# A change to a kernel

A Trainium2 kernel in raw Bass. Each change is traced through the code before it is run; then its result is given, and at the end why.

## The inputs

The reference program's inputs, by name, type and shape:

~~~text
x: float32 [2708, 256]
adj: float32 [2708, 2708]
L0_gnn_weight: float32 [256, 256]
L0_gnn_weight_u: float32 [4, 64, 1]
L0_gnn_weight_v: float32 [4, 64, 1]
L0_gnn_bias: float32 [1, 256]
L0_gnn_proj_w: float32 [256, 256]
L0_gnn_proj_b: float32 [256]
L0_ffn_gate_w: float32 [256, 16]
L0_ffn_gate_b: float32 [16]
L0_ffn_w1: float32 [16, 256, 512]
L0_ffn_b1: float32 [16, 512]
L0_ffn_w2: float32 [16, 512, 256]
L0_ffn_b2: float32 [16, 256]
L0_ffn_gamma: float32 [256]
L0_ffn_beta: float32 [256]
L1_gnn_Wqkv: float32 [256, 768]
L1_gnn_bqkv: float32 [768]
L1_gnn_Wout: float32 [256, 256]
L1_gnn_bout: float32 [256]
L1_gnn_graph_bias: float32 [1, 1, 1]
L1_ffn_ln_w: float32 [256]
L1_ffn_ln_b: float32 [256]
L1_ffn_W: float32 [256, 256]
L1_ffn_b: float32 [256]
~~~

## The kernel

This version passes the check below. Parts that the changes do not touch are left out, as marked.

~~~python
from contextlib import ExitStack
import concourse.bass as bass
from concourse import mybir
ALU = mybir.AluOpType
ACT = mybir.ActivationFunctionType
AX = mybir.AxisListType
F32 = mybir.dt.float32
F16 = mybir.dt.float16
BF16 = mybir.dt.bfloat16
U32 = mybir.dt.uint32
I32 = mybir.dt.int32
P = 128
N = 2708
D = 256
KD = D // P
# ... lines 16 to 20 left out
NPAIR = NT // 2
BATCHES = [(a, min(a + 3, NPAIR)) for a in range(0, NPAIR, 3)]
GRP = 4
NG = -(-NT // GRP)
E, F, TOPK = 16, 512, 2
FB = F // P
# ... lines 27 to 37 left out
class Phase:
# ... lines 39 to 49 left out
    def sb(self, name, shape, dt=F32):
        return self.ctx.enter_context(self.nc.sbuf_tensor(f"{self.name}_{name}", shape, dt))
# ... lines 52 to 56 left out
    def sems(self, names):
        return [self.sem(n) for n in names.split()]
# ... lines 59 to 62 left out
def bcast_rows(ap, rows):
    return ap.rearrange("(a d) -> a d", a=1).to_broadcast([rows, ap.shape[0]])
# ... lines 65 to 75 left out
def inverse_deviation(pool, mom, rs, neg_half, s0, s1, chain, base, out=None):
# ... lines 77 to 95 left out
def slot_moments(dve, x, st, mom, stats, folded, moments, arrived=None):
# ... lines 97 to 109 left out
def layer0_prepare(nc, io, keep):
    X, V, F2S, FP, ROWS, SEL, HSEL, IDB, ident, neg_half = (
        keep[n] for n in ("X", "V", "F2S", "FP", "ROWS", "SEL", "HSEL", "IDB", "ident", "neg_half"))
    with Phase(nc, "p0") as ph:
# ... lines 114 to 119 left out
        bias = ph.sb("bias", [P, 3, D])
# ... lines 121 to 130 left out
        xt = ph.sb("xt", [P, 2, KD, P])
# ... lines 132 to 140 left out
        xn_done, turned, xt_done, v_mm, p_mm, v_out, biased, x_out = (
# ... lines 142 to 354 left out
LB = 3
# ... lines 356 to 358 left out
TB = 3
HPAIR = H // 2
BANKS = [g % TB for g in range(NG)]
def layer0_attention(nc, io, keep):
    X, V, F2S, FP, ROWS, SEL, HSEL, IDB, ident, neg_half, adj, adj_in = (
        keep[n] for n in ("X", "V", "F2S", "FP", "ROWS", "SEL", "HSEL", "IDB", "ident", "neg_half", "ADJ0", "adj_in"))
    scales = keep["GW"]
    with Phase(nc, "a0") as ph:
# ... lines 367 to 371 left out
        lg = ph.sb("lg", [P, LB, N])
# ... lines 373 to 384 left out
        turned, copied = (ph.sems(" ".join(f"{n}{k}" for k in range(TB))) for n in ("turned", "copied"))
        (leaky_done, heads_in, ot_done, back, den_ok, rec_done, heads_out, x_stats, x_folded, x_moments,
         x_pchain) = ph.sems(
# ... lines 388 to 412 left out
        def copies(eng, copy, unit, groups):
            i, b, h = unit
            for g in groups:
                j, end = group(g)
                eng.wait_ge(turned[BANKS[g]], uses(unit, g))
# ... lines 418 to 454 left out
        def _(act):
# ... lines 456 to 467 left out
            def rows_of(unit):
# ... lines 469 to 472 left out
                for k in range(H):
                    act.activation(ROWS[0:3 * H, b, k, :], FP[F2ROW:F2ROW + 3 * H, bass.ds((i * 2 + b) * P, P)],
                                   ACT.Identity, scale=HSEL[F2ROW:F2ROW + 3 * H, k:k + 1]).then_inc(rows_done[b], 1)
# ... lines 476 to 498 left out
        def _(dve):
            def leaky(unit, c):
# ... lines 501 to 503 left out
                if c == 0 and unit.later(-LB):
                    dve.wait_ge(turned[BANKS[NG - 1]], uses(unit.later(-LB), NG - 1))
                dve.wait_ge(fo_done[s], number)
                dve.scalar_tensor_tensor(lg[:, unit.turn, c0:c0 + cn], f1s[:, h, c0:c0 + cn], F2S[:, bass.ds(i * 2 + b, 1), h],
                                         fo[:, s, 0:cn], ALU.add, ALU.max).then_inc(leaky_done, 1)
# ... lines 509 to 582 left out
        def _(pe):
# ... lines 584 to 599 left out
            def turn(unit, groups):
                i, b, h = unit
                pe.wait_ge(exp_done[h], tiles(unit))
                for g in groups:
# ... lines 604 to 610 left out
                    mm.then_inc(turned[BANKS[g]], 1)
# ... lines 612 to 625 left out
            def turn_back(unit):
                pe.wait_ge(ot_done, pairs(unit))
                pe.transpose(po[:, P:2 * P], ot[:, :], ident[:, :]).then_inc(back, 1)
# ... lines 629 to 667 left out
def layer1_prepare(nc, io, keep, layer1):
    X, V, ident, neg_half = (keep[n] for n in ("X", "V", "ident", "neg_half"))
    QT, KH, KL = (layer1[n] for n in ("QT", "KH", "KL"))
    W2 = 2 * P
    with Phase(nc, "p1") as ph:
# ... lines 673 to 680 left out
        xt = ph.sb("xt", [P, 2, KD, W2])
# ... lines 682 to 687 left out
        (w_in, b_in, scaled, kept0, kept, stats, moments, inv, pchain, folded, masked,
         turned, xt_done, qk_mm, full_done, high_done, low_done, placed, last_placed) = ph.sems(
            "w_in b_in scaled kept0 kept stats moments inv pchain folded masked "
            "turned xt_done qk_mm full_done high_done low_done placed last_placed")
        xn_done, v_mm, v_out = (ph.sems(f"{n}0 {n}1") for n in "xn_done v_mm v_out".split())
# ... lines 693 to 695 left out
        def _(sp):
# ... lines 697 to 700 left out
            sp.dma_start(bv[:, :], bcast_rows(io["L1_gnn_bqkv"][2 * D:3 * D], P)).then_inc(b_in, 16)
            first_adj(sp, io, layer1["ADJ1"], layer1["adj_in"])
        @block.gpsimd
        def _(pool):
# ... lines 705 to 708 left out
            for t in range(NT):
                i, b = divmod(t, 2)
                slot_deviation(pool, t, mom, rs, neg_half, moments, pchain, inv)
                if i >= 2:
                    pool.wait_ge(turned, i - 1)
                standard_rows(pool, xn[:, t % 4:t % 4 + 1, :], X[:, t:t + 1, :], rs, t).then_inc(xn_done[b], 1)
        @block.vector
        def _(dve):
# ... lines 717 to 719 left out
            def values(i, b):
                dve.wait_ge(v_mm[b], i + 1)
                dve.tensor_tensor(V[:, i * 2 + b, :, 0:HD], pv[:, b, 0:D].rearrange("p (h o) -> p h o", h=H),
                                  bv[:, :].rearrange("p (h o) -> p h o", h=H), ALU.add).then_inc(v_out[b], 1)
# ... lines 724 to 754 left out
        def _(act):
            act.wait_ge(w_in, 16)
            act.activation(wqkv[:, :, 0:D], wqkv[:, :, 0:D], ACT.Identity, scale=HD ** -0.5).then_inc(scaled, 1)
            act.wait_ge(b_in, 32)
            act.activation(bqk[:, 0, :], bqk[:, 0, :], ACT.Identity, scale=HD ** -0.5).then_inc(scaled, 1)
            act.wait_ge(scaled, 2)
            def turned_out(i):
                act.wait_ge(turned, i + 1)
                if i >= 2:
                    act.wait_ge(v_mm[1], i - 1)
                act.copy(xt[:, i % 2, :, :], pt[:, i % 2, :, :]).then_inc(xt_done, 1)
            def full_out(i):
# ... lines 767 to 769 left out
                for j in range(2):
                    for g in range(HPAIR):
                        act.activation(full[:, i % 2, j, g, :], pqk[:, i % 2, j, g, :], ACT.Identity,
                                       bias=bqk[:, j, g:g + 1]).then_inc(full_done, 1)
# ... lines 774 to 783 left out
        def _(pe):
            pe.wait_ge(w_in, 16)
            pe.wait_ge(scaled, 1)
            def turn(i):
                if i >= 2:
                    pe.wait_ge(xt_done, i - 1)
# ... lines 790 to 794 left out
                mm.then_inc(turned, 1)
            def product(i):
                pe.wait_ge(xt_done, i + 1)
# ... lines 798 to 845 left out
def layer1_attention(nc, io, keep, layer1):
    X, V, ident = keep["X"], keep["V"], keep["ident"]
    QT, KH, KL, adj, adj_in = (layer1[n] for n in ("QT", "KH", "KL", "ADJ1", "adj_in"))
    with Phase(nc, "a1") as ph:
        off = ph.sb("off", [P, N])
        gb = ph.sb("gb", [P, 1])
# ... lines 852 to 864 left out
        off_done, scaled_adj, bias_done, qk_done, biased = (
            ph.sems(f"{n}0 {n}1") for n in "off_done scaled_adj bias_done qk_done biased".split())
        neg_max, exp_done = (ph.sems(" ".join(f"{n}{h}" for h in range(H))) for n in ("neg_max", "exp_done"))
        masked = [ph.sems(" ".join(f"masked{h}{c}" for c in range(NC))) for h in range(H)]
        turned, copied = (ph.sems(" ".join(f"{n}{k}" for k in range(TB))) for n in ("turned", "copied"))
        summed, rec_done, spread_done, heads_in, heads_out, gb_in, w_in = ph.sems(
# ... lines 871 to 880 left out
        def copy_group(eng, copy, i, b, group):
            _, hp, s, c, g = group
            j, end = chunk_groups(c)[g]
            eng.wait_ge(turned[bank(group)], uses(i, b, group))
# ... lines 885 to 887 left out
        def _(sp):
# ... lines 889 to 891 left out
            sp.dma_start(bout[:, :], bcast_rows(io["L1_gnn_bout"], P)).then_inc(w_in, 16)
# ... lines 893 to 901 left out
        def _(pool):
            def bias(i, b):
# ... lines 904 to 906 left out
                pool.tensor_tensor(adj[:, b, :], adj[:, b, :], off[:, :], ALU.add).then_inc(bias_done[b], 1)
            def residual(i, b):
                xs = X[:, bass.ds(i * 2 + b, 1), :]
                pool.tensor_tensor(xs, xs, bout[:, :].rearrange("p (a d) -> p a d", a=1),
                                   ALU.add).then_inc(biased[b], 1)
            for b in range(2):
                bias(0, b)
# ... lines 914 to 916 left out
            with pool.Fori(1, NPAIR) as i:
                for b in range(2):
                    bias(i, b)
                    residual(i, b)
        @block.scalar
        def _(act):
            def exp_part(unit, c):
# ... lines 924 to 927 left out
                act.activation(sc[:, h, c0:c0 + cn], sc[:, h, c0:c0 + cn], ACT.Exp, bias=mx[:, h, NC:NC + 1],
                               accum_out=den[:, h, c:c + 1]).then_inc(exp_done[h], 1)
            def pair(i, b, hp):
                ahead = [(unit, c) for k in (2, 3) if (unit := later((i, b, 2 * hp), k)) for c in range(NC)]
                for c in range(NC):
                    for s in range(2):
                        copy_group(act, act.copy, i, b, ("turn", hp, s, c, 0))
                        if c == NC - 1 and s == 1:
                            shares = ("shares", hp)
                            act.wait_ge(turned[bank(shares)], uses(i, b, shares))
# ... lines 938 to 947 left out
        def _(dve):
            def score(unit, c):
# ... lines 950 to 953 left out
                if before:
                    read = ("turn", h // 2, h % 2, c, len(chunk_groups(c)) - 1)
                    dve.wait_ge(turned[bank(read)], uses(before[0], before[1], read))
# ... lines 957 to 960 left out
                dve.tensor_tensor_reduce(sc[:, h, c0:c0 + cn], qk[:, s, 0:cn], adj[:, b, c0:c0 + cn], 1.0,
                                         -BIG, ALU.add, ALU.max, mx[:, h, c:c + 1]).then_inc(masked[h][c], 1)
# ... lines 963 to 975 left out
            def scale_tile(i, b):
                dve.wait_ge(off_done[b], i + 1)
                dve.tensor_scalar(adj[:, b, :], adj[:, b, :], gb[:, :], None, ALU.mult).then_inc(scaled_adj[b], 1)
            def reciprocals(i, b, hp):
# ... lines 980 to 982 left out
                dve.tensor_reduce(tot[:, 0, two], den[:, two, :], AX.X, ALU.add).then_inc(summed, 1)
# ... lines 984 to 986 left out
                dve.tensor_copy(spread[:, :, :], tot[:, 1, two].rearrange("p (h a) -> p h a", a=1)
                                .to_broadcast([P, 2, HD])).then_inc(spread_done, 1)
# ... lines 989 to 993 left out
            def project(i, b, k):
                dve.wait_ge(turned[k], uses(*later((i, b, 0), H)[:2], ("project",)) if later((i, b, 0), H)
# ... lines 996 to 998 left out
                dve.tensor_tensor(xs, tp[:, k:k + 1, 0:D], xs, ALU.add).then_inc(copied[k], 1)
            def pair(i, b, hp):
                unit = (i, b, 2 * hp)
                ahead = [(u, c) for k in (3, 4) if (u := later(unit, k)) for c in range(NC)]
                for c in range(NC):
# ... lines 1004 to 1009 left out
                    if c == 1:
                        if hp == 0 and later(unit, -H):
                            project(*later(unit, -H)[:2], bank(("project",)))
                        elif hp == 0:
                            dve.wait_ge(turned[bank(("project",))], uses(i, b, ("project",)))
# ... lines 1015 to 1034 left out
        def _(pe):
# ... lines 1036 to 1056 left out
            def turn(i, b, hp, s, c):
                h = 2 * hp + s
                pe.wait_ge(exp_done[h], i * (2 * NC) + (b * NC + c + 1))
                for g, (j0, end) in enumerate(chunk_groups(c)):
                    group = ("turn", hp, s, c, g)
                    free_bank(i, b, group)
                    for j in range(j0, end):
                        col = min(j * P, LAST)
                        mm = pe.transpose(tp[:, bank(group), (j - j0) * P:(j - j0 + 1) * P],
                                          sc[:, h, col:col + P], ident[:, :])
                    mm.then_inc(turned[bank(group)], 1)
            def shares(i, b, hp):
# ... lines 1069 to 1071 left out
                pe.transpose(tp[:, bank(group), 0:P], spread[:, :, :].rearrange("p h o -> p (h o)"),
                             ident[:, :]).then_inc(turned[bank(group)], 1)
# ... lines 1074 to 1087 left out
            def project(i, b, k):
# ... lines 1089 to 1092 left out
                mm.then_inc(turned[k], 1)
            def pair(i, b, hp):
                unit = (i, b, 2 * hp)
                ahead = [(u, c) for k in (3, 4) if (u := later(unit, k)) for c in range(NC)]
                for c in range(NC):
# ... lines 1098 to 1100 left out
                    if c == 1 and hp == 0:
# ... lines 1102 to 1104 left out
                        else:
                            pe.transpose(tp[:, bank(("project",)), 0:P], ident[:, :], ident[:, :]
                                         ).then_inc(turned[bank(("project",))], 1)
# ... lines 1108 to 1119 left out
                    scores((0, 0, h), c)
            over_blocks(pe, pair)
            weighted(NPAIR - 1, 1, HPAIR - 1, NC - 1)
            pe.wait_ge(copied[0], 2 * ROUNDS * NPAIR)
            project(NPAIR - 1, 1, 0)
def moe_route(nc, io, keep, moe):
    X, ident, neg_half = (keep[n] for n in ("X", "ident", "neg_half"))
    XF, SLOT, TE = (moe[n] for n in ("XF", "SLOT", "TE"))
    GW = scales = keep["GW"]
    NA = TOPK * NT
    NQ = NA // 4
# ... lines 1131 to 1137 stand in the diff
        before = ph.sb("before", [P, P])
        kept = ph.sb("kept", [P, 1])
        ie = ph.sb("ie", [P, E])
        add_e = ph.sb("add_e", [P, NT])
        steps = ph.sb("steps", [E, NT])
        tiles_i = ph.sb("tiles_i", [E, XTILES])
        rows_i = ph.sb("rows_i", [P, P])
        starts_i = ph.sb("starts_i", [P, XTILES])
        hi = ph.sb("hi", [P, TOPK, NT])
        lo = ph.sb("lo", [P, TOPK, NT])
        above = ph.sb("above", [NA, NA])
# ... lines 1149 to 1152 left out
        xt = ph.sb("xt", [P, 2, 2, KD, P])
        lg = ph.sb("lg", [P, 2, NT, E])
        rank = ph.sb("rank", [P, NA, E])
        eq, cand = rank[:, 0:NT, :], rank[:, NT:NA, :]
# ... lines 1157 to 1162 left out
        cm = lg[0:NA, :, :, :].rearrange("j k t e -> j (k t) e")
# ... lines 1164 to 1168 left out
        past = ph.sb("past", [E, XTILES])
        base = ph.sb("base", [P, E])
        posf = ph.sb("posf", [P, 3, NA])
        in_tile = ph.sb("in_tile", [P, 2, NQ, XTILES], BF16)
        named = ph.sb("named", [P, 2, NQ, 2, XTILES], BF16)
        in_row = ph.sb("in_row", [P, 2, NQ, P], BF16)
        slot = xt[:, 0, :, :, :].rearrange("p r k c -> p (r k c)")[:, 0:3 * XTILES].rearrange("p (a x) -> p a x", a=3)
        spare = ph.sb("spare", [P, XTILES])
        tef = ph.sb("tef", [1, XTILES])
        pt = ph.ps("pt", [P, 2, 512])
        pg = ph.ps("pg", [P, 2, 512])
# ... lines 1180 to 1199 stand in the diff
                sp.dma_start(moe["W2"][:, e, :, :], io["L0_ffn_w2"][e, :, :].rearrange("(k p) f -> p k f", p=P)
                             ).then_inc(moe["w_in"], 16)
            sp.wait_ge(zero_ok, 1)
            sp.dma_start(keep["XD"][0:1, :], zero[:, :]).then_inc(stored, 16)
            for k, (a, end) in enumerate(BATCHES):
                s0, s1 = 2 * a, min(2 * end, NT - 1)
                sp.wait_ge(xf_even, end)
                sp.wait_ge(xf_odd, end)
                sp.dma_start(keep["XD"][1 + P * s0:1 + P * s1, :].rearrange("(t p) d -> p t d", p=P),
                             XF[:, s0:s1, :]).then_inc(stored, 16)
# ... lines 1210 to 1212 left out
        def _(pool):
# ... lines 1214 to 1217 left out
            for t in range(0, NT, 2):
                standard_rows(pool, XF[:, t:t + 1, :], X[:, t:t + 1, :], scales, t).then_inc(xf_even, 1)
                if t == 0:
                    pool.wait_ge(moments, 1)
                    inverse_deviation(pool, mom, rs, neg_half, 0, 1, pchain, 0, scales[:, :, NT - 1:NT]).then_inc(inv, 1)
            pool.memset(ones[:, :], 1.0).then_inc(ones_ok, 1)
            pool.memset(before[:, :], 1.0).then_inc(ones_ok, 1)
            pool.memset(kept[:, :], 1.0).then_inc(ones_ok, 1)
            pool.memset(above[:, :], 1.0).then_inc(ones_ok, 1)
            pool.memset(under[:, 0, :], float(P)).then_inc(ones_ok, 1)
            pool.memset(under[:, 1, :], 1.0).then_inc(ones_ok, 1)
            pool.memset(add_e[:, :], float(E)).then_inc(ones_ok, 1)
            pool.wait_ge(ones_ok, 7)
            pool.affine_select(out=before[:, :], in_=before[:, :], compare_op=ALU.is_gt, fill=0.0, base=0,
                               pattern=[[1, P]], channel_multiplier=-1).then_inc(consts, 1)
            pool.affine_select(out=above[:, :], in_=above[:, :], compare_op=ALU.is_gt, fill=0.0, base=0,
                               pattern=[[1, NA]], channel_multiplier=-1).then_inc(consts, 1)
            pool.affine_select(out=under[:, 0, :], in_=under[:, 0, :], compare_op=ALU.is_gt, fill=0.0, base=0,
                               pattern=[[1, E]], channel_multiplier=-1).then_inc(consts, 1)
            pool.affine_select(out=under[:, 1, :], in_=under[:, 1, :], compare_op=ALU.is_ge, fill=0.0, base=0,
                               pattern=[[1, E]], channel_multiplier=-1).then_inc(consts, 1)
            pool.affine_select(out=add_e[:, NT - 1:NT], in_=add_e[:, NT - 1:NT], compare_op=ALU.is_ge,
                               fill=float(4 * E), base=-OVER, pattern=[[0, 1]], channel_multiplier=1).then_inc(consts, 1)
            pool.affine_select(out=kept[:, :], in_=kept[:, :], compare_op=ALU.is_ge, fill=0.0, base=-OVER,
                               pattern=[[0, 1]], channel_multiplier=1).then_inc(consts, 1)
            iota(ie[:, :], [[1, E]]).then_inc(consts, 1)
            iota(steps[:, :], [[P, NT]]).then_inc(consts, 1)
            iota(tiles_i[:, :], [[1, XTILES]]).then_inc(consts, 1)
            iota(rows_i[:, :], [[1, P]]).then_inc(consts, 1)
            iota(starts_i[:, :], [[P, XTILES]]).then_inc(consts, 1)
            iota(spare[:, :], [[P, XTILES]], base=1 + TOPK * N, partition=1).then_inc(consts, 1)
            for k in range(TOPK):
                iota(hi[:, k, 0:NT - 1], [[P, NT - 1]], base=k * P * (NT - 1)).then_inc(consts, 1)
# ... lines 1251 to 1257 stand in the diff
                xs = X[:, bass.ds(t, 1), :]
# ... lines 1259 to 1265 stand in the diff
                if i >= 2:
                    pe.wait_ge(xt_done[i % 2], i // 2)
                for r in range(2):
                    for k in range(KD):
                        mm = pe.transpose(pt[:, i % 2, (r * KD + k) * P:(r * KD + k + 1) * P],
                                          XF[:, 2 * i + r, k * P:(k + 1) * P], ident[:, :])
                mm.then_inc(turned[i % 2], 1)
# ... lines 1273 to 1289 stand in the diff
            for e in range(E):
                mm = pe.matmul(pc[0:NA, e:e + 1], chosen[:, :, e], ones[:, 0:1], start=True, stop=True)
            mm.then_inc(counted, 1)
            for k in range(TOPK):
                pe.matmul(pr[:, k, 0:NT * E], before[:, :], pick[:, k, :, :].rearrange("p t e -> p (t e)"),
                          start=True, stop=False)
            pe.wait_ge(cnt_ok, 1)
            pe.matmul(pg[0:E, 0, 0:1], cnt[:, :], ones[0:NA, 0:1], start=True, stop=True).then_inc(summed, 1)
            pe.wait_ge(cm_ok, 1)
            for k in range(TOPK):
                mm = pe.matmul(pr[:, k, 0:NT * E], ones[0:NA, :],
# ... lines 1301 to 1303 left out
            pe.matmul(pg[:, 1, 0:E], ones[0:E, :], rise[:, :], start=True, stop=True).then_inc(based, 1)
            pe.matmul(pt[0:E, 0, 0:1], under[:, 1, :], til[:, :], start=True, stop=True).then_inc(ended, 1)
            for q in range(4):
                if q == 3:
                    pe.wait_ge(past_ok, 1)
                    pe.matmul(pt[0:1, 1, 0:XTILES], ones[0:E, 0:1], past[:, :], start=True,
                              stop=True).then_inc(expert_mm, 1)
                pe.wait_ge(row_ok, q + 1)
                pe.wait_ge(named_ok, 2 * q + 2)
                for j in range(NQ):
                    mm = pe.matmul(pn[:, 0:2 * XTILES], in_row[:, q % 2, j, :],
                                   named[:, q % 2, j, :, :].rearrange("p r x -> p (r x)"),
                                   start=(q + j == 0), stop=(q == 3 and j == NQ - 1))
# ... lines 1317 to 1325 stand in the diff
            act.copy(slot[:, 0, :], pn[:, XTILES:2 * XTILES]).then_inc(lo_out, 1)
        @block.vector
        def _(dve):
            dve.bn_stats(st[:, 0, :], X[:, NT - 1, :]).then_inc(stats, 1)
            standard_rows(dve, XF[:, 1:2, :], X[:, 1:2, :], scales, 1).then_inc(xf_odd, 1)
            dve.wait_ge(stats, 1)
            row_moments(dve, st, mom, 0, 1, folded, 0).then_inc(moments, 1)
            for t in range(3, NT, 2):
# ... lines 1334 to 1346 stand in the diff
            n = [0]
            def link(ins):
                n[0] += 1
                ins.then_inc(chain, 1)
                dve.wait_ge(chain, n[0])
            def over_experts(ap):
                return ap.rearrange("p (t a) -> p t a", a=1).to_broadcast([P, NT, E])
            ie_all = ie[:, :].rearrange("p (a e) -> p a e", a=1).to_broadcast([P, NT, E])
            for k in range(TOPK):
                dve.tensor_scalar(hi[:, k, NT - 1:NT], hi[:, k, NT - 1:NT], kept[:, :], None, ALU.mult)
                link(dve.tensor_scalar(lo[:, k, NT - 1:NT], lo[:, k, NT - 1:NT], kept[:, :], None, ALU.mult))
            for k in range(TOPK):
                link(dve.tensor_reduce(top[:, k, :], lg[:, k, :, :], AX.X, ALU.max))
                link(dve.tensor_tensor(eq, lg[:, k, :, :], over_experts(top[:, k, :]), ALU.is_equal))
                link(dve.scalar_tensor_tensor(cand, eq, -float(E), ie_all, ALU.mult, ALU.add))
                link(dve.tensor_reduce(idx[:, k, :], cand, AX.X, ALU.min))
                if k == 0:
                    link(dve.tensor_scalar(idxp[:, 2, :], idx[:, k, :], float(E), None, ALU.add))
                    link(dve.tensor_tensor(eq, over_experts(idxp[:, 2, :]), ie_all, ALU.is_equal))
                    link(dve.scalar_tensor_tensor(lg[:, 1, :, :], eq, -BIG, lg[:, 0, :, :],
                                                  ALU.mult, ALU.add))
            link(dve.tensor_tensor(idxp[:, 0:TOPK, :], idx[:, :, :],
                                   add_e[:, :].rearrange("p (a t) -> p a t", a=1).to_broadcast([P, TOPK, NT]), ALU.add))
            for k in range(TOPK):
                dve.tensor_tensor(pick[:, k, :, :], over_experts(idxp[:, k, :]), ie_all,
                                  ALU.is_equal).then_inc(picked, 1)
            dve.tensor_tensor(gap[:, 0, :], top[:, 1, :], top[:, 0, :], ALU.subtract).then_inc(exp_in, 1)
# ... lines 1374 to 1376 left out
            dve.tensor_tensor(cm[:, :, :], cnt[:, :].rearrange("j (a e) -> j a e", a=1).to_broadcast([NA, NA, E]),
                              above[:, :].rearrange("j (t a) -> j t a", a=1).to_broadcast([NA, NA, E]),
                              ALU.mult).then_inc(cm_ok, 1)
            dve.wait_ge(summed, 1)
            dve.tensor_copy(total[:, :], pg[0:E, 0, 0:1]).then_inc(total_ok, 1)
            dve.wait_ge(total_ok, 1)
            link(dve.tensor_scalar(full[:, :], steps[:, :], total[:, :], None, ALU.is_lt))
            dve.tensor_reduce(til[:, :], full[:, :], AX.X, ALU.add).then_inc(til_ok, 1)
# ... lines 1385 to 1387 left out
            link(dve.tensor_copy(base[:, :], pg[:, 1, 0:E]))
            dve.wait_ge(ranks, 1)
            for k in range(TOPK):
                cols = slice(k * NT, (k + 1) * NT)
                link(dve.tensor_tensor(rank[:, cols, :], pr[:, k, 0:NT * E].rearrange("p (t e) -> p t e", e=E),
                                       base[:, :].rearrange("p (a e) -> p a e", a=1).to_broadcast([P, NT, E]),
                                       ALU.add))
            link(dve.tensor_tensor(rank[:, :, :], rank[:, :, :], pick[:, :, :, :].rearrange("p k t e -> p (k t) e"),
                                   ALU.mult))
            link(dve.tensor_reduce(posf[:, 0, :], rank[:, :, :], AX.X, ALU.add))
            link(dve.tensor_scalar(posf[:, 1, :], posf[:, 0, :], 0.5 - P / 2, ROUND, ALU.add, ALU.add))
            link(dve.tensor_scalar(posf[:, 2, :], posf[:, 1, :], ROUND, None, ALU.subtract))
            link(dve.tensor_tensor(posf[:, 1, :], posf[:, 0, :], posf[:, 2, :], ALU.subtract))
            for q in range(4):
# ... lines 1402 to 1404 left out
                dve.tensor_tensor(in_tile[:, q % 2, :, :],
                                  starts_i[:, :].rearrange("p (a x) -> p a x", a=1).to_broadcast([P, NQ, XTILES]),
                                  posf[:, 2, js].rearrange("p (j a) -> p j a", a=1).to_broadcast([P, NQ, XTILES]),
                                  ALU.is_equal).then_inc(tile_ok, 1)
                dve.tensor_tensor(in_row[:, q % 2, :, :],
                                  rows_i[:, :].rearrange("p (a x) -> p a x", a=1).to_broadcast([P, NQ, P]),
                                  posf[:, 1, js].rearrange("p (j a) -> p j a", a=1).to_broadcast([P, NQ, P]),
                                  ALU.is_equal).then_inc(row_ok, 1)
                dve.wait_ge(tile_ok, q + 1)
                for r, part in enumerate((hi, lo)):
                    dve.tensor_tensor(named[:, q % 2, :, r, :], in_tile[:, q % 2, :, :],
                                      part[:, q // 2, q % 2 * NQ:(q % 2 + 1) * NQ].rearrange(
                                          "p (j a) -> p j a", a=1).to_broadcast([P, NQ, XTILES]),
# ... lines 1418 to 1423 left out
            dve.wait_ge(exp_ok, 1)
            link(dve.tensor_scalar(gap[:, 2, :], gap[:, 1, :], 1.0, None, ALU.add))
# ... lines 1426 to 1431 left out
            link(dve.tensor_tensor(slot[:, 1, :], pn[:, 0:XTILES], slot[:, 0, :], ALU.add))
# ... lines 1433 to 1436 left out
            dve.tensor_tensor(SLOT[:, 1, :], slot[:, 1, :], slot[:, 0, :], ALU.add)
            dve.tensor_tensor(slot[:, 2, :], slot[:, 1, :], slot[:, 2, :], ALU.add).then_inc(slots_ok, 1)
            dve.wait_ge(slots_ok, 1)
            dve.tensor_copy(SLOT[:, 0, :], slot[:, 2, :])
def moe_experts(nc, io, keep, moe):
    ident, TE, SLOT, W1, W2, w_in = keep["ident"], moe["TE"], moe["SLOT"], moe["W1"], moe["W2"], moe["w_in"]
    PAIRS = XTILES // 2
    with Phase(nc, "m1") as ph:
# ... lines 1445 to 1448 left out
        xt = ph.sb("xt", [P, 2, KD, P])
# ... lines 1450 to 1456 left out
        b_in, b2_in, b_ps, b_ok = ph.sems("b_in b2_in b_ps b_ok")
        staged, rows_in, turned, xt_done, hid_mm, hid_done, y_mm, y_done, stored = (
            ph.sems(f"{n}0 {n}1") for n in
            "staged rows_in turned xt_done hid_mm hid_done y_mm y_done stored".split())
# ... lines 1461 to 1464 left out
        def _(sp):
# ... lines 1466 to 1468 left out
            sp.dma_start(b2[:, :, :].rearrange("p e d -> p (e d)"),
                         bcast_rows(io["L0_ffn_b2"].rearrange("e d -> (e d)"), P)).then_inc(b2_in, 16)
        @block.gpsimd
        def _(pool):
            def gather(n):
                i, b = divmod(n, 2)
                if some(i):
                    pool.wait_ge(turned[b], i)
# ... lines 1477 to 1492 left out
        def _(pe):
            pe.wait_ge(b_in, 16)
            pe.transpose(pb[:, 0:E * FB], b1n, ident[0:E * FB, 0:E * FB]).then_inc(b_ps, 1)
            def turn(i, b):
                pe.wait_ge(rows_in[b], i * 16 + 16)
                if some(i):
                    pe.wait_ge(xt_done[b], i)
                for k in range(KD):
                    mm = pe.transpose(pt[:, b, k * P:(k + 1) * P], rows[:, b, k * P:(k + 1) * P], ident[:, :])
                mm.then_inc(turned[b], 1)
            def up(i, b):
                pe.wait_ge(staged[b], i + 1)
                pe.wait_ge(xt_done[b], i + 1)
                if some(i):
                    pe.wait_ge(hid_done[b], i * FB)
                for f in range(FB):
                    for k in range(KD):
                        mm = pe.matmul(p1[:, b, f * P:(f + 1) * P], w1[:, b, k, f * P:(f + 1) * P], xt[:, b, k, :],
# ... lines 1511 to 1538 left out
        def _(dve):
            dve.wait_ge(w_in, 2 * 16 * E)
            def stage(i, b):
# ... lines 1542 to 1545 left out
                dve.wait_ge(turned[b], i + 1)
                dve.tensor_copy(xt[:, b, :, :], pt[:, b, 0:D]).then_inc(xt_done[b], 1)
            def y_out(i, b):
# ... lines 1549 to 1553 left out
                dve.tensor_tensor(y[:, b:b + 1, :], p2[:, b:b + 1, 0:D], b2[:, bass.ds(e, 1), :],
                                  ALU.add).then_inc(y_done[b], 1)
# ... lines 1556 to 1569 left out
        def _(act):
# ... lines 1571 to 1573 left out
            with act.Fori(0, PAIRS) as i:
                for b in range(2):
                    e = expert_of(act, i, b)
                    act.wait_ge(hid_mm[b], i + 1)
                    for f in range(FB):
                        act.activation(hid[:, b, f, :], p1[:, b, f * P:(f + 1) * P], ACT.Relu,
                                       bias=b1[:, bass.ds(e * FB + f, 1)]).then_inc(hid_done[b], 1)
def moe_combine(nc, io, keep, moe):
    X, neg_half = keep["X"], keep["neg_half"]
    XF, GW = moe["XF"], moe["GW"]
    with Phase(nc, "m2") as ph:
# ... lines 1585 to 1591 left out
        w_in, stats, folded, moments, pchain, inv, first, second = ph.sems(
            "w_in stats folded moments pchain inv first second")
        loaded = ph.sems(" ".join(f"loaded{k}" for k in range(len(BATCHES))))
        z_done, zz_done, x_out = (ph.sems(" ".join(f"{n}{r}" for r in range(4)))
# ... lines 1596 to 1598 left out
        def _(sp):
            for b, (a, end) in enumerate(BATCHES):
# ... lines 1601 to 1607 left out
                if b == 0:
                    sp.dma_start(gamma[:, :], bcast_rows(io["L0_ffn_gamma"], P)).then_inc(w_in, 16)
        @block.gpsimd
        def _(pool):
            def residual(t):
                pool.wait_ge(zz_done[t % 4], t // 4 + 1)
                pool.tensor_tensor(X[:, t:t + 1, :], X[:, t:t + 1, :], zz[:, t % 4:t % 4 + 1, :],
                                   ALU.add).then_inc(x_out[t % 4], 1)
            for k, (a, end) in enumerate(BATCHES):
                pool.wait_ge(moments, k + 1)
                inverse_deviation(pool, mom, rs, neg_half, 2 * a, 2 * end, pchain, 3 * k).then_inc(inv, 1)
# ... lines 1619 to 1624 left out
        def _(act):
            for k, (a, end) in enumerate(BATCHES):
                act.wait_ge(inv, k + 1)
                for t in range(2 * a, 2 * end):
                    if t >= 4:
                        act.wait_ge(zz_done[t % 4], t // 4)
                    act.activation(z[:, t % 4, :], XF[:, t, :], ACT.Identity, scale=rs[:, 0, t:t + 1],
                                   bias=rs[:, 1, t:t + 1]).then_inc(z_done[t % 4], 1)
        @block.vector
        def _(dve):
            def weigh(a, end):
                for t in range(2 * a, 2 * end):
                    dve.scalar_tensor_tensor(XF[:, t, :], got[:, 0, t, :], GW[:, 0, t:t + 1], XF[:, t, :],
                                             ALU.mult, ALU.add).then_inc(first, 1)
# ... lines 1639 to 1645 left out
            def second_part(t):
                dve.wait_ge(first, t + 1)
                dve.scalar_tensor_tensor(XF[:, t, :], got[:, 1, t, :], GW[:, 1, t:t + 1], XF[:, t, :],
                                         ALU.mult, ALU.add).then_inc(second, 1)
            def stat(t):
                dve.wait_ge(second, t + 1)
                dve.bn_stats(st[:, t, :], XF[:, t, :]).then_inc(stats, 1)
# ... lines 1653 to 1659 left out
            for k, (a, end) in enumerate(BATCHES):
                dve.wait_ge(loaded[k], 16 * TOPK * (2 if 2 * end == NT else 1))
                weigh(a, end)
                dve.wait_ge(stats, 2 * end)
                row_moments(dve, st, mom, 2 * a, 2 * end, folded, 3 * k).then_inc(moments, 1)
# ... lines 1665 to 1671 left out
def layer1_ffn(nc, io, keep):
    X, ident, neg_half = (keep[n] for n in ("X", "ident", "neg_half"))
    with Phase(nc, "f1") as ph:
# ... lines 1675 to 1692 left out
        (w_in, w_ps, w_sb, w_scaled, ones_done, c_mm, last_mm, cchain, c_done, x_stats, x_folded, x_moments, x_pchain,
         x_inv, h_done, out_done, stored) = ph.sems(
            "w_in w_ps w_sb w_scaled ones_done c_mm last_mm cchain c_done x_stats x_folded x_moments x_pchain "
            "x_inv h_done out_done stored")
        each = lambda n: ph.sems(" ".join(f"{n}{g}" for g in range(NPAIR)))
        turned, yt_done, h_mm, tanh_done, g_done, silu_done, stat_done, y_done, res_done = (
            each(n) for n in "turned yt_done h_mm tanh_done g_done silu_done stat_done y_done res_done".split())
        folded, moments, pchain, inv = (ph.sems(" ".join(f"{n}{k}" for k in range(len(BATCHES))))
# ... lines 1701 to 1709 left out
        def _(sp):
            sp.dma_start(wn[:, :, :], io["L1_ffn_W"].rearrange("(k p) o -> p k o", p=P)).then_inc(w_in, 16)
            sp.dma_start(bb[:, :], bcast_rows(io["L1_ffn_b"], P)).then_inc(w_in, 16)
# ... lines 1713 to 1724 left out
        def blend(dve, i, g):
# ... lines 1726 to 1728 left out
            dve.scalar_tensor_tensor(gg[:, g, :, :], th[:, g, :, :], 0.01, src, ALU.mult,
                                     ALU.add).then_inc(g_done[g], 1)
        def stats(dve, i, g):
# ... lines 1732 to 1735 left out
            if g == BATCHES[k][1] - 1:
# ... lines 1737 to 1739 left out
                row_moments(dve, st, mom, 2 * a, 2 * z, folded[k], i * 3).then_inc(moments[k], 1)
# ... lines 1741 to 1747 left out
        def elementwise_pool(pool, i):
            for k, (a, z) in enumerate(BATCHES):
                pool.wait_ge(moments[k], i + 1)
                pool.nop(nofuse=True)
                inverse_deviation(pool, mom, rs, neg_half, 2 * a, 2 * z, pchain[k], i * 3).then_inc(inv[k], 1)
                pool.wait_ge(inv[k], i + 1)
# ... lines 1754 to 1771 left out
        def _(dve):
# ... lines 1773 to 1777 left out
            dve.tensor_scalar(last[:, :], ones[:, :], ident[:, P - 1:P], None, ALU.mult).then_inc(w_scaled, 1)
# ... lines 1779 to 1783 left out
            dve.tensor_tensor(call[:, :], pm[:, 0, 0:D], bb[:, :], ALU.add).then_inc(cchain, 1)
# ... lines 1785 to 1788 left out
            dve.scalar_tensor_tensor(wl[:, KD - 1, :], call[:, :], ident[:, P - 1:P], wl[:, KD - 1, :], ALU.mult,
                                     ALU.add).then_inc(c_done, 1)
# ... lines 1791 to 1795 left out
            for g in range(NPAIR):
                dve.wait_ge(h_mm[g], ITERS)
                dve.tensor_tensor(X[:, 2 * g:2 * g + 2, :], pm[:, g % RING, :].rearrange("p (r d) -> p r d", r=2),
                                  X[:, 2 * g:2 * g + 2, :], ALU.add).then_inc(out_done, 1)
        def turned_out(act, i, g):
            act.wait_ge(turned[g], i)
# ... lines 1802 to 1837 left out
        def turn(pe, i, g):
# ... lines 1839 to 1846 left out
            mm.then_inc(turned[g], 1)
# ... lines 1848 to 1893 left out
def build(nc, io):
    with ExitStack() as whole:
# ... lines 1896 to 1899 left out
        for name, rows in (("XD", 1 + N), ("YD", 1 + TOPK * N + XTILES * P)):
            keep[name] = nc.dram_tensor(name, (rows, D), F32).ap()
        adj_in = [whole.enter_context(nc.semaphore(f"adj_in{k}")) for k in range(4)]
        early = whole.enter_context(ExitStack())
        keep.update(buffers(early, GW=([P, TOPK, NT],)))
        with ExitStack() as part:
            layer0 = buffers(part, V=([P, NT, H, VW],), F2S=([P, NT, H],),
                             FP=([P, NT * P], BF16), ROWS=([P, 2, H, P], BF16),
                             HSEL=([P, H],), IDB=([P, P], BF16), SEL=([P, H, P], BF16), ADJ0=([P, 2, N],))
# ... lines 1909 to 1911 left out
        with ExitStack() as part:
            moe = buffers(part, XF=([P, NT, D],), SLOT=([P, 2, XTILES], U32), TE=([1, XTILES], I32))
            moe["GW"] = keep["GW"]
            with ExitStack() as weights:
                moe.update(buffers(weights, W1=([P, E, KD, F],), W2=([P, E, FB, D],)),
                           w_in=weights.enter_context(nc.semaphore("expert_weights_in")))
# ... lines 1918 to 1938 left out
    arrays, io = {}, {}
# ... lines 1940 to 1942 left out
        io[name] = nc.dram_tensor(f"in_{name}", a.shape, _mybir.dt.from_np(a.dtype), kind="ExternalInput").ap()
# ... lines 1944 to 1947 left out
~~~

## The check

Each version is built for the chip and then run in the instruction-level simulator with its race detector on. The run must end, and the outputs must be finite and agree with the reference within bounds. A version can fail by a data race, a semaphore race, a deadlock, NaN or inf, wrong values, a read of memory that it has not written, or a refusal by the build. The simulator fills memory that was never written with NaN and refuses most reads of bytes that still belong to an earlier tile.

## Change 1, to the kernel above

~~~diff
--- before.py
+++ after.py
@@ -1131,7 +1131,7 @@
     ROUND = 1.5 * 2.0 ** 23 * P
     with Phase(nc, "m0") as ph:
         gw = ph.sb("gw", [P, KD, E])
-        gb = ph.sb("gb", [P, E])
+        gb = ph.sb("gb", [E, 1])
         beta = ph.sb("beta", [P, D])
         zero = ph.sb("zero", [1, D])
         ones = ph.sb("ones", [P, P])
@@ -1180,20 +1180,22 @@
         pr = ph.ps("pr", [P, 2, 512])
         pc = ph.ps("pc", [P, 512])
         pn = ph.ps("pn", [P, 512])
-        (w_in, ones_ok, consts, stats, moments, inv, pchain, folded, chain, exp_in, exp_ok, picked,
+        (w_in, beta_in, ones_ok, consts, stats, moments, inv, pchain, folded, chain, exp_in, exp_ok, picked,
          slots_ok, xf_even, xf_odd, zero_ok, stored, counted, cnt_ok, cm_ok, summed, total_ok, til_ok, rise_ok,
          based, ranks, ends_ok, ended, past_ok, expert_mm, tile_ok, row_ok, named_ok, slot_mm, lo_out, spared) = ph.sems(
-            "w_in ones_ok consts stats moments inv pchain folded chain exp_in exp_ok picked "
+            "w_in beta_in ones_ok consts stats moments inv pchain folded chain exp_in exp_ok picked "
             "slots_ok xf_even xf_odd zero_ok stored counted cnt_ok cm_ok summed total_ok til_ok rise_ok "
             "based ranks ends_ok ended past_ok expert_mm tile_ok row_ok named_ok slot_mm lo_out spared")
-        turned, xt_done, g_mm, lg_done = (
-            ph.sems(f"{n}0 {n}1") for n in "turned xt_done g_mm lg_done".split())
+        turned, xt_done, g_mm, by_expert, by_row, lg_done = (
+            ph.sems(f"{n}0 {n}1") for n in "turned xt_done g_mm by_expert by_row lg_done".split())
+        gate = rank[0:E, :, :].rearrange("e j x -> e (j x)")[:, 0:4 * P].rearrange("e (s c) -> e s c", s=2)
         block = ph.block()
         @block.sync
         def _(sp):
             sp.dma_start(gw[:, :, :], io["L0_ffn_gate_w"].rearrange("(k p) e -> p k e", p=P)).then_inc(w_in, 16)
-            sp.dma_start(gb[:, :], bcast_rows(io["L0_ffn_gate_b"], P)).then_inc(w_in, 16)
-            sp.dma_start(beta[:, :], bcast_rows(io["L0_ffn_beta"], P)).then_inc(w_in, 16)
+            with nc.allow_non_contiguous_dma(reason="one value per expert"):
+                sp.dma_start(gb[:, :], io["L0_ffn_gate_b"].rearrange("(e a) -> e a", a=1)).then_inc(w_in, 16)
+            sp.dma_start(beta[:, :], bcast_rows(io["L0_ffn_beta"], P)).then_inc(beta_in, 16)
             for e in range(E):
                 sp.dma_start(moe["W1"][:, e, :, :], io["L0_ffn_w1"][e, :, :].rearrange("(k p) f -> p k f", p=P)
                              ).then_inc(moe["w_in"], 16)
@@ -1251,7 +1253,7 @@
                 iota(hi[:, k, NT - 1:NT], [[0, 1]], base=k * P * (NT - 1) + P * (NT - 2)).then_inc(consts, 1)
                 iota(lo[:, k, 0:NT - 1], [[0, NT - 1]], base=1 + k * (P - OVER), partition=1).then_inc(consts, 1)
                 iota(lo[:, k, NT - 1:NT], [[0, 1]], base=1 + (k + 1) * (P - OVER), partition=1).then_inc(consts, 1)
-            pool.wait_ge(w_in, 48)
+            pool.wait_ge(beta_in, 16)
             pool.wait_ge(xf_even, NPAIR)
             pool.wait_ge(xf_odd, NPAIR)
             with pool.Fori(0, NT) as t:
@@ -1259,7 +1261,7 @@
                 pool.tensor_tensor(xs, xs, beta[:, :].rearrange("p (a d) -> p a d", a=1), ALU.add)
         @block.tensor
         def _(pe):
-            pe.wait_ge(w_in, 48)
+            pe.wait_ge(w_in, 32)
             def turn(i):
                 pe.wait_ge(xf_even, i + 1)
                 pe.wait_ge(xf_odd, i + 1)
@@ -1273,17 +1275,27 @@
             def product(i):
                 pe.wait_ge(xt_done[i % 2], i // 2 + 1)
                 if i >= 2:
+                    pe.wait_ge(by_expert[i % 2], i // 2)
+                for k in range(KD):
+                    mm = pe.matmul(pg[0:E, i % 2, 0:2 * P], gw[:, k, :], xt[:, i % 2, :, k, :],
+                                   start=(k == 0), stop=(k == KD - 1))
+                mm.then_inc(g_mm[i % 2], 1)
+            def rows_back(i):
+                pe.wait_ge(by_expert[i % 2], i // 2 + 1)
+                if i >= 2:
                     pe.wait_ge(lg_done[i % 2], i // 2)
                 for r in range(2):
-                    for k in range(KD):
-                        mm = pe.matmul(pg[:, i % 2, r * E:(r + 1) * E], xt[:, i % 2, r, k, :], gw[:, k, :],
-                                       start=(k == 0), stop=(k == KD - 1))
-                mm.then_inc(g_mm[i % 2], 1)
+                    mm = pe.transpose(pg[:, i % 2, 2 * P + r * E:2 * P + (r + 1) * E],
+                                      gate[:, i % 2, r * P:(r + 1) * P], ident[0:E, 0:E])
+                mm.then_inc(by_row[i % 2], 1)
             turn(0)
             for i in range(NPAIR):
                 if i < NPAIR - 1:
                     turn(i + 1)
                 product(i)
+                if i:
+                    rows_back(i - 1)
+            rows_back(NPAIR - 1)
             pe.wait_ge(consts, 12 + 4 * TOPK)
             pe.wait_ge(picked, 2)
             chosen = pick[:, :, :, :].rearrange("p k t e -> p (k t) e")
@@ -1317,9 +1329,19 @@
                 mm.then_inc(slot_mm, 1)
         @block.scalar
         def _(act):
+            def with_bias(i):
+                act.wait_ge(g_mm[i % 2], i // 2 + 1)
+                if i >= 2:
+                    act.wait_ge(by_row[i % 2], i // 2)
+                act.activation(gate[:, i % 2, :], pg[0:E, i % 2, 0:2 * P], ACT.Identity,
+                               bias=gb[:, :]).then_inc(by_expert[i % 2], 1)
+            act.wait_ge(w_in, 32)
             for i in range(NPAIR):
                 act.wait_ge(turned[i % 2], i // 2 + 1)
                 act.copy(xt[:, i % 2, :, :, :], pt[:, i % 2, :]).then_inc(xt_done[i % 2], 1)
+                if i:
+                    with_bias(i - 1)
+            with_bias(NPAIR - 1)
             act.wait_ge(exp_in, 1)
             act.activation(gap[:, 1, :], gap[:, 0, :], ACT.Exp).then_inc(exp_ok, 1)
             act.wait_ge(slot_mm, 4)
@@ -1334,13 +1356,10 @@
                 if t == NT - 1:
                     dve.wait_ge(inv, 1)
                 standard_rows(dve, XF[:, t:t + 1, :], X[:, t:t + 1, :], scales, t).then_inc(xf_odd, 1)
-            dve.wait_ge(w_in, 48)
             for i in range(NPAIR):
-                dve.wait_ge(g_mm[i % 2], i // 2 + 1)
-                dve.tensor_tensor(lg[:, 0, 2 * i:2 * i + 2, :],
-                                  pg[:, i % 2, 0:2 * E].rearrange("p (r e) -> p r e", r=2),
-                                  gb[:, :].rearrange("p (a e) -> p a e", a=1).to_broadcast([P, 2, E]),
-                                  ALU.add).then_inc(lg_done[i % 2], 1)
+                dve.wait_ge(by_row[i % 2], i // 2 + 1)
+                dve.tensor_copy(lg[:, 0, 2 * i:2 * i + 2, :], pg[:, i % 2, 2 * P:2 * P + 2 * E].rearrange(
+                    "p (r e) -> p r e", r=2)).then_inc(lg_done[i % 2], 1)
             for b in range(2):
                 dve.wait_ge(lg_done[b], (NPAIR + 1 - b) // 2)
             dve.wait_ge(consts, 12 + 4 * TOPK)
~~~

### Trace

1. Hunks in order.
   - `gb` goes from `[P, E]` to `[E, 1]`.
   - New semaphores are `beta_in`, `by_expert0/1` and `by_row0/1`. A new view `gate` lies over `rank`, partitions 0 to 15.
   - The DMAs for `gw` and `gb` count on `w_in` (32 in all), and `beta` counts on `beta_in`.
   - Pool waits `beta_in` 16 and PE waits `w_in` 32.
   - `product` now writes `pg[0:E, i % 2, 0:256]`. New `rows_back` writes `pg[:, i % 2, 256:288]`.
   - ACT gains `with_bias`. It reads `pg` columns 0:256 and writes `gate`.
   - DVE copies `pg` columns 256:288 to `lg` and loses its `w_in` wait.

2. Shapes. N = 2708 gives 22 row tiles, so NT = 22, NPAIR = 11 and NA = 44. `rank` holds 44 * 16 = 704 floats per partition. `gate` takes 4 * 128 = 512 of them as `[16, 2, 256]`, which fits. `gw[:, k, :]` is 128 x 16 stationary and `xt[:, i % 2, :, k, :]` is 128 x (2 x 128) moving, so the output is 16 x 256, 1 KiB of a 2 KiB bank. The output is one flat run against a two-dimension operand; the element counts agree. Each transpose takes 16 x 128 with `ident[0:E, 0:E]` and gives 128 x 16. Columns 256 to 287 stay in the same bank. TensorE writes only PSUM, and ACT and DVE may read it as fp32.

3. Loaded operands. Is `gb` present before ACT reads it? `act.wait_ge(w_in, 32)` needs both DMAs in full, and nothing else increments `w_in`. `gb` is `[16, 1]`, on the same partitions as the ACT input `pg[0:E]`. PE reads `gw` behind the same count. `beta` has its own count and Pool waits 16. The removed DVE `w_in` wait guarded `gb`, which DVE no longer reads.

4. The alias with `rank`. `eq` and `cand` are views of `rank`, written by DVE in the top-k part. DVE reaches that part after waiting `by_row` for all eleven pairs, and each `by_row` fires on the last transpose that reads `gate` for that pair. PE matmuls complete in program order, so both transposes are done by then. The ACT write came before through `by_expert`. No printed earlier writer of `rank` exists in this phase, and `slot` lies over `xt`. Reuse of a `gate` slot: `with_bias(2)` waits `by_row[0]` >= 1, the transposes of pair 0. That also closes.

5. Could the new chain block? PE: turn 0, turn 1, product 0, turn 2, product 1, rows_back 0, turn 3, product 2, rows_back 1, turn 4, product 3, rows_back 2. ACT: copy 0, copy 1, bias 0, copy 2, bias 1, copy 3, bias 2. `rows_back(0)` needs bias 0, which needs copy 1 and product 0; both come earlier. `product(2)` needs `by_expert[0]` >= 1, bias 0. Bias 2 needs product 2 and rows_back 0. `rows_back(2)` needs `lg_done[0]` >= 1, DVE's copy of pair 0, which in the new chain needs rows_back 0. Middle trip i = 6: `product(6)` needs `by_expert[0]` >= 3, bias 4, behind copy 5, whose turn precedes product 4. At the end, `rows_back(10)` needs `by_expert[0]` >= 6 (pairs 0, 2, 4, 6, 8, 10: six) and `lg_done[0]` >= 5, pair 8. DVE's final waits are (11 + 1) // 2 = 6 and 5. No cycle.

6. Accumulation bits. `product` opens and closes its group in consecutive PE instructions, and `rows_back` comes after. A later `start` in the same bank clears bits, not data. The transposed columns are not accumulated upon, so the values survive.

7. Bank sharing between engines. Bank `i % 2` of `pg` now holds two regions: columns 0:256 (PE writes, ACT reads) and columns 256:288 (PE writes, DVE reads). The Trainium skill's PSUM page says that two different engines on one bank and 32-partition quadrant collide even at disjoint columns, reads against reads included, and asks for semaphores by bank. What keeps `product(i)` off bank `i % 2` while DVE copies pair i - 2 out of it? The old `product` waited `lg_done[i % 2]` >= i // 2. The new one waits `xt_done[i % 2]` and `by_expert[i % 2]`, both ACT increments. The `lg_done` wait has moved to `rows_back(i)`, which PE issues after `product(i)` and `product(i + 1)`.

8. Search for an indirect order, i = 4. Before `product(4)` PE has passed `rows_back(2)` (`lg_done[0]` >= 1, pair 0) and `rows_back(3)` has not been issued. DVE's copy of pair 2 increments `lg_done[0]` to 2, first awaited in `rows_back(4)`. `turn(5)` waits `xf_even` and `xf_odd` at 6; DVE makes all its `xf_odd` increments before any copy, so they order nothing after a copy. `xt_done` and `by_expert` come from ACT, which waits `turned`, `g_mm` and `by_row`, never `lg_done`. So the DVE read of `pg[:, 0, 256:288]`, partitions 0 to 127, and the PE write of `pg[0:16, 0, 0:256]` share bank 0, quadrant 0, with nothing between them. The same already holds at i = 2 with pair 0: DVE may be late in its `xf_odd` loop, and `product(2)` runs without it.

9. A second pairing. ACT's `with_bias(i)` reads bank `i % 2`, quadrant 0, after `g_mm` and `by_row[i % 2]` >= i // 2. That count says that the transposes of pair i - 2 finished, not that DVE copied them. For i = 2, ACT's read and DVE's copy of pair 0 are unordered as well. ACT against PE is covered: `rows_back(i)` waits `by_expert` of its own pair, and `product(i + 2)` waits it too.

10. How likely is real overlap? After `rows_back(2)`, PE has four transposes of `turn(5)` before `product(4)`, so a prompt DVE copy may slip ahead in time. That is a timing gap, not an ordering. A detector that goes by orders at bank grain reports it; one that compares only bytes would not, since columns 0:256 and 256:288 are disjoint.

11. Later uses. `pg[0:E, 0, 0:1]` and `pg[:, 1, 0:E]` are written after `picked` 2, which follows all `lg_done` waits on DVE and, through `by_row`, all ACT reads. These are ordered.

12. Weighing. Values, counts, aliasing and legality all close. What stays open is the PSUM bank shared by PE or ACT with DVE after the `lg_done` wait left `product`; the orders are absent on every schedule. The forecast is a PSUM bank conflict between `product(i)` (or `with_bias(i)`) and DVE's copy of pair i - 2, with a pass left only if the detector works by bytes or by actual overlap.

Verdict before the run: it fails with a data race (chance of passing: 27 in 100).

### Result

The version failed with a data race.

~~~text
PsumBankConflict: PSUM bank conflict (core 0): DVE READ(m0_pg) and the earlier PE WRITE(m0_pg) both use PSUM bank 2, partitions 0-31, and nothing orders them: the earlier instruction is PE instruction #5178 and engine DVE is only synchronized with PE instructions through #5172.
Prior Instruction I-10718 :  PE Matmult out=[dt.float32@m0_pg_set:[[1024, 16], [1, 256]]] in=[dt.float32@m0_xt_set+128:[[1024, 128], [256, 2], [1, 128]], dt.float32@m0_gw_set+16:[[32, 128], [1, 16]]] start_tensor_calc=False stop_tensor_calc=True tile_size=(128, 32) tile_position=(0, 0)  update:S[m0_g_mm0]++1
Current Instruction I-11005 : DVE TensorCopy wait:S[m0_by_row0]>=1 out=[dt.float32@m0_lg_set:[[704, 128], [1, 32]]] in=[dt.float32@m0_pg_set+256:[[1024, 128], [1, 32]]]  update:S[m0_lg_done0]++1
~~~

## Trying a fix

Step 8 found this at i = 2. PE #5178 is the second matmul of `product(2)`; DVE's copy of pair 0 knows PE only through #5172, by `by_row0` >= 1. `product` must again wait `lg_done`, which also orders step 9's ACT read through `g_mm`.

~~~diff
--- before.py
+++ after.py
@@ -1277,4 +1277,5 @@
                 if i >= 2:
                     pe.wait_ge(by_expert[i % 2], i // 2)
+                    pe.wait_ge(lg_done[i % 2], i // 2)
                 for k in range(KD):
                     mm = pe.matmul(pg[0:E, i % 2, 0:2 * P], gw[:, k, :], xt[:, i % 2, :, k, :],
~~~

`product(i)` now starts after DVE's copy of pair i - 2, and ACT's `with_bias(i)` follows through `g_mm`. No cycle arises: PE issues `rows_back(i - 2)` before `product(i)`, and its bias needs only copy i - 1 and `product(i - 2)`. The next `lg_done` increment needs `rows_back(i)`, so the count is exact. What remains is a second fault hidden so far, perhaps an unprinted user of `rank`; a pass is likely. Chance of passing: 90 in 100.

The patched version passed the check.

The pass bears out the missing `lg_done` order; the patched version was not run on a chip. The patch cures the fault: it restores in `product` the `lg_done` wait that change 1 had moved to `rows_back`. The "only" in the try's "its bias needs only copy i - 1 and `product(i - 2)`" is false: for i >= 4, `with_bias(i - 2)` also waits `by_row[i % 2]`, which `rows_back(i - 4)` has raised earlier. The `lg_done` wait in `rows_back` is now redundant.

## Why change 1 failed

The Trainium skill's PSUM page gives the rule: two engines on one bank and 32-partition quadrant must be ordered, even at disjoint columns. Before the change, the `lg_done[i % 2]` wait in `product` kept PE off the bank until DVE had copied it. By that page, a real overlap on a chip raises `PSUM_COLLISION` and can give wrong data; whether timing makes them overlap is not run.

The trace in hindsight. The forecast before the run was right, although its verdict left a 27 in 100 chance of passing. Steps 7 and 8 decided it and hold. The result settles step 10's doubt about grain: between two engines in PSUM the check goes by bank and 32-partition quadrant, not by bytes.

Step 9's second pairing follows from the code, but the message does not report it. In the patched version it is closed without a wait of ACT's own, since `g_mm` now follows a `product` that has waited for DVE. Step 4 speaks only of printed writers of `rank`, so its closing of that alias rests partly on left-out lines.

To carry over. When a change puts a second engine's region into a PSUM bank already in use, or moves a wait from one producer to another, check every write and read of that bank and 32-partition quadrant against every other engine's accesses to them, not only the accesses to the same columns.
